# A change to a kernel

A Trainium2 kernel in raw Bass. Each change is traced through the code before it is run; then its result is given, and at the end why.

## The inputs

From the reference program:

~~~python
kernel_name = 'mk_vit_tower_d2_tok_img4096_r4_d197e6'
~~~

The reference program's inputs, by name, type and shape:

~~~text
x: float32 [32, 64, 64, 2]
L0_tok_A_abslog: float32 [64, 64]
L0_tok_A_phase: float32 [64, 64]
L0_attn_Wq: float32 [1024, 1024]
L0_attn_Wk: float32 [1024, 1024]
L0_attn_Wv: float32 [1024, 1024]
L0_attn_Wo: float32 [1024, 1024]
L0_ffn_w_idx: int32 [1024, 1024]
L0_ffn_absmax: float32 [16384]
L0_ffn_bias: float32 [1024]
L1_attn_W_in: float32 [4096, 1024]
L1_attn_conv_w: float32 [2048, 4]
L1_attn_conv_b: float32 [2048]
L1_attn_Wx: float32 [96, 2048]
L1_attn_dt_ln_w: float32 [64]
L1_attn_b_ln_w: float32 [16]
L1_attn_c_ln_w: float32 [16]
L1_attn_Wdt: float32 [2048, 64]
L1_attn_dt_bias: float32 [2048]
L1_attn_A: float32 [2048, 16]
L1_attn_D_param: float32 [2048]
L1_attn_W_out: float32 [1024, 2048]
L1_ffn_W_base: float32 [1024, 1024]
L1_ffn_b_base: float32 [1024]
L1_ffn_W_router: float32 [8, 1024]
L1_ffn_A: float32 [8, 16, 1024]
L1_ffn_B: float32 [8, 1024, 16]
~~~

## The kernel

This version passes the check below. Parts that the changes do not touch are left out, as marked.

~~~python
from contextlib import ExitStack
import numpy as np
import concourse.bass as bass
from concourse import mybir
F32 = mybir.dt.float32
F32R = mybir.dt.float32r
BF16 = mybir.dt.bfloat16
I32 = mybir.dt.int32
ALU = mybir.AluOpType
ACT = mybir.ActivationFunctionType
AXX = mybir.AxisListType.X
P = 128
NSEQ, S, E = 32, 64, 1024
NMODE = 64
KC = E // P
NB = 8
NBLK = NSEQ // NB
T = NB * S
DI = 2048
DC = DI // P
NST, RDT, TAPS = 16, 64, 4
PRM = RDT + 2 * NST
NEXP, RANK = 8, 16
LORA_SCALE = 2.0
PI = float(np.pi)
NF4 = [-1.0, -0.6961928009986877, -0.5250730514526367, -0.39491748809814453, -0.28444138169288635,
       -0.18477343022823334, -0.09105003625154495, 0.0, 0.07958029955625534, 0.16093020141124725,
       0.24611230194568634, 0.33791524171829224, 0.44070982933044434, 0.5626170039176941,
       0.7229568362236023, 1.0]
QKV0, WO0, FFN0, WIN0, GATE0, WOUT0, LA0, LB0, BASE0, NSTRIP = 0, 24, 32, 40, 56, 72, 88, 89, 90, 98
RAW = 2
SPL = 4
AHEAD = 3
G = NST // 2
# ... lines 35 to 42 stand in the diff
CCOL = {}
def constants():
    cols, at = [], 0
    def put(name, a):
        nonlocal at
        a = np.asarray(a, np.float32).reshape(P, -1)
        CCOL[name] = (at, a.shape[1])
        at += a.shape[1]
        cols.append(a)
    put("ident", np.eye(P))
    put("mean", np.full((P, P), 1.0 / E))
    inv = (1.0 / np.float32(10000.0) ** (np.arange(0, 64, 2, dtype=np.float32) / np.float32(64))).astype(np.float32)
    ang = (np.arange(S, dtype=np.float32)[None, :] * inv[:, None]).astype(np.float32)
    ang = np.tile(np.repeat(ang, 2, axis=0), (2, 1))
    put("cos", np.cos(ang.astype(np.float64)))
    put("sin", np.sin(ang.astype(np.float64)))
    q = np.arange(P)[:, None] % S
    put("causal", np.where(np.arange(S)[None, :] > q, -1e9, 0.0))
    rms = np.zeros((P, P))
    rms[0:RDT, 0:RDT] = 1.0 / RDT
    for a in (RDT, RDT + NST):
        rms[a:a + NST, a:a + NST] = 1.0 / NST
    put("rms", rms)
    put("over32", np.full((P, 32), 1.0 / 32))
    put("pick8", np.arange(P)[:, None] % 32 == np.arange(NEXP)[None, :])
    put("eps_ln", np.full((P, 1), 1e-5))
    put("eps_rms", np.full((P, 1), 1e-6))
    re, im = np.r_[np.ones(64), np.zeros(64)], np.r_[np.zeros(64), np.ones(64)]
    put("phase", np.stack([0.25 * re, 0.25 * im, np.full(P, 0.25), 0.5 * re, 0.5 * im], 1))
    put("phase_rad", np.stack([0.25 * re, 0.25 * im, np.full(P, 0.25), 0.5 * re, 0.5 * im], 1) * 2 * np.pi)
    put("half_pi", np.full((P, 1), np.pi / 2))
# ... lines 74 to 123 left out
def strip_use(i0, jj, n):
    return i0 // n + jj * (4 // n)
class Own:
    def __init__(self, eng, sem, start=0):
        self.eng, self.sem, self.start, self.n = eng, sem, start, 0
# ... lines 129 to 132 left out
def tower(nc, ins, out, nblk=NBLK, stop=9):
    with ExitStack() as ctx:
        def sem(name):
            return ctx.enter_context(nc.semaphore(name))
        def sb(name, shape, dt=F32, c=ctx):
            return c.enter_context(nc.sbuf_tensor("sb_" + name, shape, dt))
# ... lines 139 to 141 left out
        c_rows = nc.dram_tensor("c_rows", [NBLK, NQ, 1, NB * 4 * S], F32, kind="Internal").ap()
# ... lines 143 to 152 left out
        with ExitStack() as c:
# ... lines 154 to 161 left out
            hT = sb("hT", [P, NBLK, KC, NB, S], F32, c)
# ... lines 163 to 173 left out
            with ExitStack() as c2:
                low = sb("low", [P, 2, FG, 4, 32], F32, c2)
                low_im = sb("low_im", [P, FG, 4, 32], F32, c2)
                high_ = sb("high", [P, 2, 2, FG, NBLK, KC, NB], F32, c2)
        xs = sb("xs", [P, T])
        hs = xs
        with ExitStack() as c:
            cb_lo = sb("cb_lo", [P, 2, NB, 4, S], F32, c)
# ... lines 182 to 186 left out
        with ExitStack() as c:
# ... lines 188 to 192 left out
            rstd = sb("rstd", [P, T], F32, c)
            rcos = sb("rcos", [P, NB, S], F32, c)
            rsin = sb("rsin", [P, NB, S], F32, c)
            with ExitStack() as c2:
                qc = sb("qc", [P, T], F32, c2)
                qs = sb("qs", [P, T], F32, c2)
                kc = sb("kc", [P, T], F32, c2)
                ks = sb("ks", [P, T], F32, c2)
                vf = sb("vf", [P, T], F32, c2)
                vT = sb("vT", [P, T], F32, c2)
                sm = sb("sm", [P, NB, S], F32, c2)
                pT = sb("pT", [P, T], F32, c2)
                ao = sb("ao", [P, NB, S], F32, c2)
                smx = sb("smx", [P, 2, NB], F32, c2)
            with ExitStack() as c2:
                sq = sb("sq", [P, KC, T], F32, c2)
                tA = sb("tA", [P, T], F32, c2)
                tB = tA
                rt = sb("rt", [P, 8, 32], F32, c2)
        with ExitStack() as c:
            lb = [sb(f"lb{n}", [P, KC, P], F32R, c) for n in range(2)]
            wT = sb("wT", [P, T], F32, c)
            w16 = sb("w16", [P, T // P, P], F32, c)
            hwh = sb("hwh", [P, T], F32R, c)
            hwl = sb("hwl", [P, T], F32R, c)
        with ExitStack() as c:
            sb("over_lb", [P, 4, T], F32, c)
            cv = sb("cv", [P, 2, NB, S], F32, c)
        with ExitStack() as c:
            sb("over_x_and_r", [P, 5 * KC + 1, T], F32, c)
            gt = sb("gt", [P, 2, T], F32, c)
# ... lines 224 to 231 stand in the diff
            du = sb("du", [P, T], F32, c)
            spt = sb("spt", [P, 2, T], F32, c)
            dlt = sb("dlt", [P, 2, T], F32, c)
            wdt = sb("wdt", [RDT, 2, P], F32, c)
            dgD = sb("dgD", [P, 2, 64], F32, c)
        with ExitStack() as c:
            sb("over_ah", [P, KC, T], F32, c)
            yh = sb("yh", [P, DC, T], F32R, c)
            yl = sb("yl", [P, DC, T], F32R, c)
        psg = ctx.enter_context(nc.psum_tensor("psg", [P, 4, 512], F32))
        psx = ctx.enter_context(nc.psum_tensor("psx", [P, 4, 512], F32))
        s_cst = sem("s_cst")
        s_mode = sem("s_mode")
        s_x = sem("s_x")
        s_tab = sem("s_tab")
        s_tabA = sem("s_tabA")
        s_px = sem("s_px")
        s_modes = sem("s_modes")
        s_filt = sem("s_filt")
        s_hT = sem("s_hT")
        s_h0 = sem("s_h0")
        s_dqi = [sem(f"s_dqi{n}") for n in range(2)]
        s_dqw = [sem(f"s_dqw{n}") for n in range(2)]
        s_dq = sem("s_dq")
        s_dqf = sem("s_dqf")
        s_mka, s_mkd, s_away = sem("s_mka"), sem("s_mkd"), sem("s_away")
        s_useda, s_usedd = sem("s_useda"), sem("s_usedd")
        s_diag, s_keep = sem("s_diag"), sem("s_keep")
        s_dqa = [sem(f"s_dqa{n}") for n in range(2)]
        s_raw = [sem(f"s_raw{n}") for n in range(RAW)]
        s_wh, s_wl, s_strip = sem("s_wh"), sem("s_wl"), sem("s_strip")
        s_h = sem("s_h")
        s_out = sem("s_out")
        s_upd = sem("s_upd")
        s_mean, s_xc, s_sq, s_squ = sem("s_mean"), sem("s_xc"), sem("s_sq"), sem("s_squ")
        s_r0, s_xh, s_xl = sem("s_r0"), sem("s_xh"), sem("s_xl")
        s_rstd, s_rT, s_gr = sem("s_rstd"), sem("s_rT"), sem("s_gr")
        s_act = sem("s_act")
        s_qk, s_perm, s_rot, s_logit = sem("s_qk"), sem("s_perm"), sem("s_rot"), sem("s_logit")
        s_ein, s_exp, s_prob, s_ptm, s_ptc = sem("s_ein"), sem("s_exp"), sem("s_prob"), sem("s_ptm"), sem("s_ptc")
        s_vT, s_vtm = sem("s_vT"), sem("s_vtm")
        s_v, s_pv, s_ao, s_ah, s_al = sem("s_v"), sem("s_pv"), sem("s_ao"), sem("s_ah"), sem("s_al")
        s_conv, s_u, s_gt = sem("s_conv"), sem("s_u"), sem("s_gt")
        s_gst = [sem(f"s_gst{n}") for n in range(2)]
        s_gin = [sem(f"s_gin{n}") for n in range(2)]
        s_wdt = [sem(f"s_wdt{n}") for n in range(2)]
        s_prm, s_prms, s_prmA, s_xs = sem("s_prm"), sem("s_prms"), sem("s_prmA"), sem("s_xs")
        s_z = sem("s_z")
        s_crow, s_cb = sem("s_crow"), sem("s_cb")
        s_bt, s_dgB = sem("s_bt"), sem("s_dgB")
        s_tr, s_duT, s_ur = sem("s_tr"), sem("s_duT"), sem("s_ur")
        s_hst, s_hld = sem("s_hst"), sem("s_hld")
        s_part, s_fin, s_dlc = sem("s_part"), sem("s_fin"), sem("s_dlc")
        s_settle = sem("s_settle")
        s_own = {n: sem(f"s_own_{n}") for n in ("norm", "soft", "conv", "scale", "prm", "sp", "y", "route")}
        s_dm, s_sp, s_sp1, s_sp2, s_dlt = sem("s_dm"), sem("s_sp"), sem("s_sp1"), sem("s_sp2"), sem("s_dlt")
        s_pd = sem("s_pd")
        s_dA, s_w, s_scan, s_p, s_acc, s_y = sem("s_dA"), sem("s_w"), sem("s_scan"), sem("s_p"), sem("s_acc"), sem("s_y")
# ... lines 290 to 295 stand in the diff
        s_hs = sem("s_hs")
        s_rout, s_w16, s_wTm, s_wT, s_hw, s_hwh, s_hwl = (sem(n) for n in (
            "s_rout", "s_w16", "s_wTm", "s_wT", "s_hw", "s_hwh", "s_hwl"))
        s_rex = sem("s_rex")
        s_base = sem("s_base")
        s_xfree = sem("s_xfree")
        s_sqc, s_var, s_fm, s_fmc, s_lg = sem("s_sqc"), sem("s_var"), sem("s_fm"), sem("s_fmc"), sem("s_lg")
        CR_STRIP, CR_WL, CR_UPD, CR_CONV, CR_U, CR_GT = 1, 2, 4, 4, 2, 4
        CR_DM, CR_DLT, CR_SCAN, CR_Y = 2, 1, 2, 2
        block = ctx.enter_context(nc.Block())
        LNU = 4 * KC
        SCALES = 2 + 2 * KC
        UPDS = 4 * KC
        def strip_done(b, i):
            return b * NSTRIP + i + 1 + CR_STRIP
        def block_in(b, k):
            return u[:, k, :] if b else hT[:, 0, k, :, :].rearrange("p b s -> p (b s)")
        def slot(b, i):
            return (b * NSTRIP + i) % SPL
        def high(b, i):
            return lb[0][:, :, :] if i == LB0 else wh[:, slot(b, i), :, :]
        def rest(b, i):
            return lb[1][:, :, :] if i == LB0 else wl[:, slot(b, i), :, :]
        def settle(eng):
            eng.sem_inc(s_settle, 1)
        def loop(eng, n):
            settle(eng)
            return eng.Fori(0, n)
        def load_codes(eng, i):
            m, q = i // 2, i % 2
            for c in range(2):
# ... lines 327 to 329 left out
        def _(sp):
# ... lines 331 to 358 left out
            def strips(b, i0, n4, src, s0):
                with loop(sp, n4) as jj:
                    for q in range(4):
                        i = i0 + q
                        sp.wait_ge(s_wl, b * NSTRIP + jj * 4 + (i - RAW) + 1 + CR_WL)
                        sp.dma_start(raw[:, i % RAW, :, :].rearrange("p k c -> p (k c)"), src[jj * 4 + (s0 + q)]
                                     ).then_inc(s_raw[i % RAW], 16)
            def first_strips(b, i0=0, i1=4):
                for i in range(i0, i1):
# ... lines 368 to 370 left out
            for b in range(nblk):
# ... lines 372 to 382 left out
                if stop >= 4:
# ... lines 384 to 390 left out
                    for i in range(WOUT0, WOUT0 + 4):
# ... lines 392 to 411 left out
                    sp.wait_ge(s_p, (b + 1) * (DC * G - TAIL))
                    settle(sp)
                    sp.dma_start(h[:, :, :], h0[b]).then_inc(s_hld, 16)
                    strips(b, WOUT0 + 4, 3, ins["w"], WOUT0 + 4 - KC)
# ... lines 416 to 441 left out
        def _(pool):
            pool.sem_inc(s_out, 16)
            def split(b, i0, jj=0):
                i = b * NSTRIP + jj * 4 + i0
                pool.wait_ge(s_wh, i + 1)
                pool.tensor_tensor(rest(b, i0), raw[:, i0 % RAW, :, :],
                                   high(b, i0).bitcast(F32), ALU.subtract).then_inc(s_wl, 1)
            def splits(b, i0, i1):
                for i in range(i0, i1):
                    split(b, i)
            def split_loop(b, i0, n4):
                with loop(pool, n4) as jj:
                    for q in range(4):
                        split(b, i0 + q, jj)
            pool.sem_inc(s_wl, CR_WL)
            for b in range(nblk):
# ... lines 458 to 462 left out
                if stop >= 4:
                    split_loop(b, WIN0, 8)
                    splits(b, WOUT0, WOUT0 + AHEAD)
# ... lines 466 to 470 left out
                    for m in range(DC):
                        for g in range(G - TAIL if m == DC - 1 else G):
                            k, j = g // 2, g % 2
                            x = wst[:, (m * NQ + k) % RING, 4 * j:4 * j + 4, :, :].rearrange("p b n s -> p (b n s)")
                            cb = (cb_lo, cb_hi)[k // 2][:, k % 2, 4 * j:4 * j + 4, :, :].rearrange("p b n s -> p (b n s)")
                            pool.wait_ge(s_scan, b * DC * G + m * G + g + 1 + CR_SCAN)
# ... lines 477 to 481 left out
                    splits(b, WOUT0 + AHEAD, WOUT0 + 4)
                    split_loop(b, WOUT0 + 4, 3)
# ... lines 484 to 486 left out
        def _(act):
# ... lines 488 to 543 left out
            def split(b, i0, jj=0):
                act.wait_ge(s_raw[i0 % RAW], 16 * (b * (NSTRIP // RAW) + strip_use(i0, jj, RAW) + 1))
                if b or i0 >= SPL:
                    act.wait_ge(s_strip, strip_done(b, jj * 4 + (i0 - SPL)))
                A(high(b, i0), raw[:, i0 % RAW, :, :], ACT.Copy).then_inc(s_wh, 1)
# ... lines 549 to 566 left out
            for b in range(nblk):
                act.preload_act_table_set(LN_EXP)
                if stop >= 2:
# ... lines 570 to 600 left out
                    with loop(act, 2) as jj:
                        for q in range(4):
                            if stop >= 3:
                                split(b, WO0 + AHEAD + q, jj)
                            elif q < 1:
                                pass
# ... lines 607 to 609 left out
                if stop >= 3:
                    norm(b, 1)
                    if stop >= 4:
                        with loop(act, 2) as jj:
                            for q in range(4):
                                split(b, FFN0 + AHEAD + q, jj)
# ... lines 616 to 618 left out
                if stop >= 4:
# ... lines 620 to 622 left out
                    with loop(act, DC // 4) as jj:
                        for q in range(4):
                            m = jj * 4 + q
                            split(b, WIN0 + AHEAD + q, jj)
# ... lines 627 to 644 left out
                    def settled(m):
                        act.wait_ge(s_dlt, b * DC + m + 1 + CR_DLT)
                        A(dlt[:, m % 2, :], psg[:, 2, :], ACT.Copy).then_inc(s_dlc, 1)
                    def transposed(m):
                        act.wait_ge(s_tr, b * DC + m + 1)
                        if m >= 2:
                            act.wait_ge(s_ur, b * DC * G + (m - 1) * G)
# ... lines 652 to 666 left out
                    def decay(m, k):
                        act.wait_ge(s_dlc, b * DC + m + 1)
                        if m * NQ + k >= RING:
                            act.wait_ge(s_scan, b * DC * G + m * G + 2 * k + 2 - 2 * RING + CR_SCAN)
                        for n in range(4):
                            ins_ = A(dA[:, (m * NQ + k) % RING, :, n, 1:S], dlt[:, m % 2, :].rearrange("p (b s) -> p b s", b=NB)[:, :, 1:S],
# ... lines 673 to 682 left out
                    def c_store():
                        act.wait_ge(s_xs, b + 1)
                        for k in range(NQ):
                            act.dma_start(c_rows[b, k, 0].rearrange("(b n s) -> n b s", b=NB, n=4),
                                          xs[RDT + NST + 4 * k:RDT + NST + 4 * k + 4, :].rearrange("p (b s) -> p b s", b=NB)
                                          ).then_inc(s_crow, 16)
                    def c_spread(k):
                        act.wait_ge(s_crow, 16 * NQ * (b + 1))
                        act.wait_ge(s_hst, 16 * b + 16)
                        act.dma_start((cb_lo, cb_hi)[k // 2][:, k % 2, :, :, :].rearrange("p b n s -> p (b n s)"),
                                      c_rows[b, k].to_broadcast([P, NB * 4 * S])).then_inc(s_cb, 16)
                    def gate(m, x):
                        act.wait_ge(s_gr, b * DC + m + 1)
                        act.wait_ge(s_gst[m % 2], b * 16 * (DC // 2) + m // 2 * 16 + 16)
                        A(gt[:, m % 2, :], x, ACT.Silu).then_inc(s_gt, 1)
                        act.wait_ge(s_gt, b * DC + m + 1 + CR_GT)
                        settle(act)
                        act.dma_start(gates[b, m], gt[:, m % 2, :]).then_inc(s_gst[m % 2], 16)
                    for m in range(DC):
                        split(b, GATE0 + AHEAD + m)
                        if m < DC - 1:
                            gate(m, psg[:, m % 2, :])
                        if m == 1:
                            prm_square()
                        if m == 2:
                            act.preload_act_table_set(LN_EXP)
                            prm_root()
                        if m == 4:
                            c_store()
                        if m in (6, 8, 9, 11):
                            c_spread((6, 8, 9, 11).index(m))
                        if m == 7:
                            act.preload_act_table_set(LN_EXP)
                            soft(0)
                        if m == 9:
                            diagonal(0)
                        if m == 10:
                            settled(0)
                        if m == 11:
                            transposed(0)
# ... lines 723 to 734 stand in the diff
                        if m == 0:
                            act.wait_ge(s_z, b + 1)
                        decay(m, 2)
                        if m == 1:
                            for q in range(2):
                                act.wait_ge(s_gst[q], b * (16 * (DC // 2)) + 16 * (DC // 2) + 16)
                        if m >= 1:
                            parts(m - 1)
                        decay(m, 3)
                        if m == 0:
                            gate(DC - 1, gt[:, 1, :])
                            act.preload_act_table_set(LN_EXP)
                        if 1 <= m < DC - 1:
                            settled(m + 1)
                        if m < DC - 1:
                            decay(m + 1, 0)
                            transposed(m + 1)
                            decay(m + 1, 1)
                            if m % 2 == 1:
                                summed(m - 1)
                            diagonal(m + 1)
                    summed(DC - 2)
                    def y_high(ms):
                        for m in ms:
# ... lines 759 to 771 stand in the diff
                    norm(b, 3)
                    split(b, BASE0 + 2)
                    split(b, BASE0 + 3)
                    act.wait_ge(s_rex, 2 * b + 1)
                    A(rt[:, 5, 0:4], rt[:, 5, 0:4], ACT.Exp).then_inc(s_rex, 1)
                    split(b, BASE0 + 4)
                    act.wait_ge(s_wTm, b + 1)
                    A(wT[:, :], psx[:, 1, :], ACT.Copy).then_inc(s_wT, 1)
                    act.wait_ge(s_hw, b + 1)
                    A(hwh[:, :], wT[:, :], ACT.Copy).then_inc(s_hwh, 1)
                    if b + 1 < nblk:
                        mean_copy(b + 1)
                    for i in range(BASE0 + 5, NSTRIP):
                        split(b, i)
        @block.tensor
        def _(pe):
            mm = pe.matmul
            pe.wait_ge(s_mode, 80)
            pe.wait_ge(s_diag, 16)
            def dequant(i):
                q = i % 2
                if i >= 2:
                    pe.wait_ge(s_dq, i - 1)
                def codes(n, mask, first, last):
                    for part in range(PART0[n], PART0[n + 1]):
                        for r in range(2):
                            ins_ = mm(psx[64 * r:64 * r + 64, q, :], dg[:, part, :].bitcast(BF16), mask[:, r, :],
                                      start=(first and part == PART0[n]), stop=(last and part == PART0[n + 1] - 1))
                    return ins_
                for j in range(BY_DVE[i]):
                    at = DVE0[i] + j
# ... lines 803 to 807 left out
                    codes(BY_DVE[i] + j, mka[:, at % RING_ACT, :, :], False, j == BY_ACT[i] - 1).then_inc(s_useda, 1)
            def filters(g):
                pe.wait_ge(s_px, g + 1)
                for n in range(FG // 2):
                    at = g * FG // 2 + n
                    if at >= 4:
                        pe.wait_ge(s_hT, at - 3)
                    for e in range(2):
                        for part in range(2):
                            ins_ = mm(psg[:, at % 4, 256 * e:256 * e + 256], low[:, g % 2, 2 * n + e, :, :].rearrange("p a b -> p (a b)"),
                                      high_[:, g % 2, part, 2 * n + e, :, :, :].rearrange("p b k c -> p (b k c)"),
                                      start=(part == 0), stop=(part == 1))
                    ins_.then_inc(s_filt, 1)
            for i in range(EARLY):
                dequant(i)
            for g in range(S // FG):
                filters(g)
                for i in LATE[g]:
                    dequant(i)
            pe.wait_ge(s_cst, 16 * 6)
            pe.wait_ge(s_dq, HALVES)
            def strip(b, i0, jj, bank, X, Xl, start=True, stop_=True, k0=0, between=None):
                pe.wait_ge(s_wl, b * NSTRIP + jj * 4 + i0 + 1 + CR_WL)
                s_ = slot(b, i0)
                n = 0
                for w_, x_ in ((wh, X), (wl, X), (wh, Xl)):
                    for k in range(KC):
                        ins_ = mm(psg[:, bank, :], w_[:, s_, k, :], x_[:, k0 + k, :],
                                  start=start and n == 0, stop=stop_ and n == 3 * KC - 1)
                        n += 1
                        if n == KC + 4 and between:
# ... lines 839 to 844 stand in the diff
                        lambda k: pe.wait_ge(s_xl, b * LNU + L * KC + k + 1))
            def over_tiles(bank, weights, x, k):
                for c in range(4):
                    ins_ = mm(psx[32 * c:32 * c + 32, bank, :], weights(k + c), x(k + c), start=(k == 0), stop=(k == 4))
                return ins_
            def stat(b, L, k):
                if k % 4 == 3:
                    pe.wait_ge(s_sq, b * LNU + L * KC + k + 1)
                    over_tiles(1, lambda n: C("over32"), lambda n: sq[:, n, :], k - 3).then_inc(s_squ, 1)
            def variance(b, L):
                pe.wait_ge(s_sqc, 4 * b + L + 1)
                mm(psx[:, 1, :], C("mean"), tA[:, :], start=True, stop=True).then_inc(s_var, 1)
            def pair_of(b, i0, banks, X, Xl, ready):
                def highs(k):
                    ready[0](k)
                    for s in range(2):
                        for n, w_ in enumerate((wh, wl)):
                            mm(psg[:, banks[s], :], w_[:, slot(b, i0 + s), k, :], X[:, k, :], start=(k == 0 and n == 0), stop=False)
                def lows(s, ks):
                    for k in ks:
                        ready[1](k)
                        ins_ = mm(psg[:, banks[s], :], wh[:, slot(b, i0 + s), k, :], Xl[:, k, :], start=False, stop=(k == KC - 1))
                        if k == KC - 1:
                            ins_.then_inc(s_strip, 1)
                for s in range(2):
                    pe.wait_ge(s_wl, b * NSTRIP + i0 + s + 1 + CR_WL)
                return highs, lows
            def strip_pair(b, i0, banks, X, Xl, ready, L):
                highs, lows = pair_of(b, i0, banks, X, Xl, ready)
                for k in range(KC):
                    highs(k)
# ... lines 876 to 898 left out
            def out_rest(b, i0, p, X, Xl):
                for m in range(2, KC):
                    upd(b, 8 * p + m - 3)
                    strip(b, i0 + m % 4, m // 4, m % 4, X, Xl)
            def out_loop(b, i0, p, X, Xl, ready, L):
                upd(b, 8 * p + 1 - 3)
                strip_pair(b, i0, (0, 1), X, Xl, ready, L)
                out_rest(b, i0, p, X, Xl)
            for b in range(nblk):
                if stop >= 2:
# ... lines 909 to 917 left out
                    def weighted(j):
                        pe.wait_ge(s_ptc, b * KC + j)
                        settle(pe)
                        for par in range(2):
                            for bb in range(par, NB, 2):
# ... lines 923 to 929 left out
                    def logits(j):
# ... lines 931 to 934 left out
                        for bb in range(NB):
# ... lines 936 to 987 left out
                if stop >= 4:
# ... lines 989 to 1025 left out
                    def drives(m, g):
                        k, j = g // 2, g % 2
                        if g == 0:
                            pe.wait_ge(s_duT, b * DC + m + 1)
                        pe.wait_ge(s_scan, b * DC * G + m * G + g - 1 + CR_SCAN)
                        for e in range(2):
                            i = 2 * j + e
                            for c in range(2):
                                for r in range(2):
                                    r0 = 64 * r
                                    ins_ = mm(psx[64 * c:64 * c + 64, 2 * j + r, :].rearrange("p (a t e) -> p a t e", a=8, e=2)[:, :, :, e],
                                              duT[r0:r0 + 64, m % 2, i * P + 64 * c:i * P + 64 * c + 64],
                                              dgB[r0:r0 + 64, i, k, :, :, :], start=True, stop=True)
                        ins_.then_inc(s_ur, 1)
                    def sums(m, k, half):
                        if half == 0:
# ... lines 1042 to 1047 left out
                            else:
                                pe.wait_ge(s_p, b * (DC * G - TAIL) + m * G + 2 * k + 2)
                            settle(pe)
                        for c in range(2):
                            for r in range(2):
                                r0 = 64 * r
                                last = k == NQ - 1 and half == 1
                                ins_ = mm(psg[64 * c:64 * c + 64, r, :], C("fold")[r0:r0 + 64, :],
                                          wst[r0:r0 + 64, (m * NQ + k) % RING, :, 2 * half + c, :],
# ... lines 1057 to 1073 left out
                    def out_highs(m, bank, ks):
                        for k in ks:
                            i = WOUT0 + 2 * m + k // KC
                            if k in (YH_ORDER[0], YH_ORDER[KC]):
                                pe.wait_ge(s_wl, b * NSTRIP + i + 1 + CR_WL)
                            pe.wait_ge(s_yh, b * DC + YH_AT[k] + 1)
                            for n, w_ in enumerate((wh, wl)):
                                mm(psg[:, bank, :], w_[:, slot(b, i), k % KC, :], yh[:, k, :],
                                   start=(k == YH_ORDER[0] and n == 0), stop=False)
                    def out_lows(m, bank):
                        for k in range(DC):
                            pe.wait_ge(s_yl, b * DC + YL_AT[k] + 1)
                            ins_ = mm(psg[:, bank, :], wh[:, slot(b, WOUT0 + 2 * m + k // KC), k % KC, :], yl[:, k, :],
# ... lines 1087 to 1089 left out
                    def sums_due(step):
                        if step >= 0:
                            m, at = step // G, step % G
                            sums(m, at // 2, at % 2)
                    def prm_sums():
                        for m in range(DC):
                            pe.wait_ge(s_u, b * DC + m + 1 + CR_U)
                            ins_ = mm(psx[0:PRM, 0, :], wxT[:, m, :], u[:, m, :], start=(m == 0), stop=(m == DC - 1))
                        ins_.then_inc(s_prm, 1)
                    def prm_means():
                        pe.wait_ge(s_prms, b + 1)
                        mm(psx[0:PRM, 1, :], C("rms", 0, PRM)[0:PRM, :], sq[0:PRM, 0, :], start=True, stop=True).then_inc(s_prm, 1)
                    def b_columns():
                        pe.wait_ge(s_xs, b + 1)
                        for i in range(XT):
                            ins_ = pe.transpose(psg[:, 3, i * PRM:(i + 1) * PRM], tokens(xs[0:PRM, :], i),
                                                C("ident", 0, PRM)[0:PRM, :])
                        ins_.then_inc(s_bt, 1)
                    for m in range(DC):
                        if m < 2:
                            pe.wait_ge(s_conv, b * DC + DC - 4 + m + 1 + CR_CONV)
                        pe.wait_ge(s_gt, b * DC + m - 1 + CR_GT)
                        strip(b, GATE0 + m, 0, m % 2, xh, xl)
                        if m == 1:
                            prm_sums()
                        if m == 2:
                            prm_means()
                        if m == 5:
                            b_columns()
                        if m == 7:
                            delta(0)
                        if m == 10:
                            logarithm(0)
                        if m == 11:
                            transposes(0)
# ... lines 1125 to 1134 stand in the diff
                            if g == G - 1 and m < DC - 2:
                                delta(m + 2)
                            if g == G - 1 and m == DC - 1:
                                out_highs(0, 3, YH_ORDER[0:4])
                            sums_due(m * G + g - 3)
                            if g == 2 and 1 <= m < DC - 1:
                                logarithm(m + 1)
                            if g == 4 and m < DC - 1:
                                transposes(m + 1)
                            if g == 4 and m >= 1:
                                finals(m - 1, m < DC - 1)
                    sums_due(DC * G - 3)
                    out_highs(0, 3, YH_ORDER[4:5])
                    for step in range(DC * G - 2, DC * G):
                        sums_due(step)
                    out_highs(0, 3, YH_ORDER[5:8])
                    pe.wait_ge(s_yc, b * (DC // 2) + DC // 2)
                    finals(DC - 1, False)
                    out_highs(0, 3, YH_ORDER[8:16])
                    out_highs(1, 1, YH_ORDER)
                    out_lows(0, 3)
                    out_lows(1, 1)
                    settle(pe)
                    with pe.Fori(1, 4) as jj:
                        for q in range(2):
                            upd(b, 16 + jj * 2 + q - 1)
                            strip(b, WOUT0 + 2 * q, jj, q, yh, yl, True, False)
                            strip(b, WOUT0 + 2 * q + 1, jj, q, yh, yl, False, True, KC)
                if stop >= 5:
                    norm(b, 3)
                    upd(b, 24)
# ... lines 1166 to 1219 left out
        def _(v):
# ... lines 1221 to 1335 left out
            def powers(g):
# ... lines 1337 to 1342 left out
                for e in range(2):
                    for blk in range(NBLK):
                        tt(high_[:, g % 2, e, :, blk, :, :],
                           coef[:, e, a:z, blk * NB:(blk + 1) * NB].unsqueeze(2).to_broadcast([P, FG, KC, NB]),
                           tabs[:, e, a:z, 4:12].unsqueeze(3).to_broadcast([P, FG, KC, NB]), ALU.mult)
# ... lines 1348 to 1370 left out
            def norm(b, L):
# ... lines 1372 to 1389 left out
                if L == 0:
                    r = rstd[:, :].rearrange("p (b s) -> p b s", b=NB)
# ... lines 1392 to 1396 left out
            def hk(m):
                return h[:, m, :] if isinstance(m, int) else h[:, bass.ds(m, 1), :].rearrange("p o t -> p (o t)")
# ... lines 1399 to 1405 left out
            def add_loop(b, i0, which, L=None):
                if L is not None:
                    start_sum(b, L)
                for m in range(KC):
                    if True:
# ... lines 1411 to 1413 left out
                        else:
                            v.wait_ge(s_strip, strip_done(b, m + i0))
# ... lines 1416 to 1429 left out
            def over_b(name, lo=0, hi=P):
                return C(name)[lo:hi, :].unsqueeze(1).to_broadcast([hi - lo, NB, S])
            for b in range(nblk):
                if stop >= 2:
                    norm(b, 0)
                    for j in range(KC + 1):
                        if j >= 1:
# ... lines 1437 to 1440 left out
                            for e in range(2):
                                r = slice(64 * e, 64 * e + 64)
                                ins_ = tt(sm[r, :, :], psx[r, 2 + e, :].rearrange("p (b s) -> p b s", b=NB),
# ... lines 1444 to 1446 left out
                            tt(sm[:, :, :], sm[:, :, :], smx[:, 0, :].unsqueeze(2).to_broadcast([P, NB, S]),
# ... lines 1448 to 1451 left out
                            tt(sm[:, :, :], sm[:, :, :], smx[:, 1, :].unsqueeze(2).to_broadcast([P, NB, S]),
                               ALU.mult).then_inc(s_prob, 1)
                        if j < KC:
                            for t, (xcos, xsin) in enumerate(((qc, qs), (kc, ks))):
# ... lines 1456 to 1458 left out
                                src = psg[:, t, :].rearrange("p (b s) -> p b s", b=NB)
                                tt(xcos[:, :].rearrange("p (b s) -> p b s", b=NB), src, rcos[:, :, :], ALU.mult)
                                tt(xsin[:, :].rearrange("p (b s) -> p b s", b=NB), src, rsin[:, :, :], ALU.mult
# ... lines 1462 to 1497 left out
                if stop >= 4:
                    v.wait_ge(s_upd, b * UPDS + 16 + CR_UPD)
                    norm(b, 2)
                    with loop(v, DC // 4) as jj:
                        for q in range(4):
                            m = jj * 4 + q
                            own = Own(v, s_own["conv"], b * 4 * DC + m * 4)
                            x = psg[:, q, :].rearrange("p (b s) -> p b s", b=NB)
# ... lines 1506 to 1525 left out
                        v.wait_ge(s_ln, b * DC + m + 1)
                        if m >= 1:
                            v.wait_ge(s_tr, b * DC + m)
                        tt(du[:, :], x, u[:, m, :], ALU.mult).then_inc(s_dlt, 1)
                    def gated(m):
                        v.wait_ge(s_fin, b * DC + m + 1)
                        v.wait_ge(s_gin[m % 2], 16 * (b * (DC // 2) + m // 2 + 1))
                        tt(u[:, m, :], psg[:, 2, :], gin[:, m % 2, :], ALU.mult).then_inc(s_yo, 1)
                    def scan(m, g):
                        k, j = g // 2, g % 2
                        v.wait_ge(s_ur, b * DC * G + m * G + g + 1)
                        if j == 0:
                            v.wait_ge(s_dA, b * DC * NQ + m * NQ + k + 1)
                            if m * NQ + k >= RING:
                                v.wait_ge(s_acc, b * DC * NQ + m * NQ + k + 1 - RING)
                        x = (m * NQ + k) % RING
                        v.tensor_tensor_scan(wst[:, x, 4 * j:4 * j + 4, :, :].rearrange("p b n s -> p (b n s)"),
                                             dA[:, x, 4 * j:4 * j + 4, :, :].rearrange("p b n s -> p (b n s)"),
                                             psx[:, 2 * j:2 * j + 2, :].rearrange("p a t -> p (a t)"), 0.0,
                                             ALU.mult, ALU.add).then_inc(s_scan, 1)
                    def prm_norm():
                        v.wait_ge(s_prmA, b + 1)
                        own = Own(v, s_own["prm"], b * 4)
                        newton(own, psx[0:PRM, 1, :], C("eps_rms")[0:PRM, :], sq[0:PRM, 1, :], sq[0:PRM, 1, :])
                        stt(xs[0:PRM, :], psx[0:PRM, 0, :], lnw[0:PRM, :], sq[0:PRM, 1, :], ALU.mult, ALU.mult).then_inc(s_xs, 1)
                    def diagonals():
                        v.wait_ge(s_bt, b + 1)
                        for i in range(XT):
                            for e in range(2):
                                ins_ = tt(dgB[:, i, :, e, :, :],
                                          psg[:, 3, i * PRM + RDT:i * PRM + RDT + NST].rearrange("p (k n) -> p k n", n=4)
# ... lines 1557 to 1568 stand in the diff
                            prm_norm()
# ... lines 1570 to 1576 stand in the diff
                        if m == 13:
                            soft_sum(1)
                        if m == 14:
# ... lines 1580 to 1586 stand in the diff
                                drive_sum(m + 1)
                            if g == 6 and m >= 2 and m % 2 == 0:
                                gated(m - 1)
                    def product(g):
                        x = wst[:, (DC * NQ - 1) % RING, 4 * (g % 2):4 * (g % 2) + 4, :, :].rearrange("p b n s -> p (b n s)")
                        cb = cb_hi[:, 1, 4 * (g % 2):4 * (g % 2) + 4, :, :].rearrange("p b n s -> p (b n s)")
                        v.wait_ge(s_scan, b * DC * G + (DC - 1) * G + g + 1 + CR_SCAN)
                        tt(x, x, cb, ALU.mult).then_inc(s_pd, 1)
                    def y_low(ks):
                        for k in ks:
                            v.wait_ge(s_yh, b * DC + YH_AT[k] + 1)
                            tt(yl[:, k, :], u[:, k, :], yh[:, k, :].bitcast(F32), ALU.subtract).then_inc(s_yl, 1)
                    v.wait_ge(s_p, (b + 1) * (DC * G - TAIL))
                    for g in range(G - TAIL, G):
                        product(g)
                    y_low(YL_ORDER[0:4])
                    v.wait_ge(s_acc, (b + 1) * DC * NQ - 2)
                    y_low(YL_ORDER[4:8])
                    gated(DC - 1)
                    v.wait_ge(s_acc, (b + 1) * DC * NQ)
                    y_low(YL_ORDER[8:16])
                    start_sum(b, 3)
                    v.wait_ge(s_hld, 16 * b + 16)
                    for m in range(KC):
                        v.wait_ge(s_strip, strip_done(b, m * 2 + 1 + WOUT0))
                        tt(hk(m), hk(m), psg[:, m % 2 if m else 3, :], ALU.add).then_inc(s_upd, 1)
                        if m < KC - 1:
                            add_to_sum(b, 3, m)
                if stop >= 5:
                    v.wait_ge(s_upd, b * UPDS + 24 + CR_UPD)
                    norm(b, 3)
# ... lines 1618 to 1688 left out
def kernel(**inputs):
# ... lines 1690 to 1700 left out
    got = r.results[0]["out_0"].reshape(NBLK, P, KC, NB, S)
    return np.ascontiguousarray(got.transpose(0, 3, 4, 2, 1)).reshape(NSEQ, S, E)
~~~

## The check

Each version is built for the chip and then run in the instruction-level simulator with its race detector on. The run must end, and the outputs must be finite and agree with the reference within bounds. A version can fail by a data race, a semaphore race, a deadlock, NaN or inf, wrong values, a read of memory that it has not written, or a refusal by the build. The simulator fills memory that was never written with NaN and refuses most reads of bytes that still belong to an earlier tile.

## Change 1, to the kernel above

~~~diff
--- before.py
+++ after.py
@@ -35,8 +35,8 @@
 NQ = NST // 4
 XT = T // P
 RING = 3
-YH_ORDER = list(range(KC)) + [12, 13, 8, 9, 10, 11, 14, 15]
-YL_ORDER = [0, 1, 2, 3, 8, 9, 10, 11, 12, 13, 4, 5, 6, 7, 14, 15]
+YH_ORDER = list(range(DC))
+YL_ORDER = [0, 1, 2, 3, 8, 9, 10, 11, 4, 5, 6, 7, 12, 13, 14, 15]
 YH_AT = {k: n for n, k in enumerate(YH_ORDER)}
 YL_AT = {k: n for n, k in enumerate(YL_ORDER)}
 TAIL = 2
@@ -224,8 +224,8 @@
         with ExitStack() as c:
             cb_hi = sb("cb_hi", [P, 2, NB, 4, S], F32, c)
             dgB = sb("dgB", [P, XT, NQ, 2, 4, 32], F32, c)
-            dA = sb("dA", [P, RING, NB, 4, S], F32, c)
-            wst = sb("wst", [P, RING, NB, 4, S], F32, c)
+            ring = sb("ring", [P, RING, 2, NB, 4, S], F32, c)
+            dA, wst = ring[:, :, 0, :, :, :], ring[:, :, 1, :, :, :]
             twin = sb("twin", [P, 2, T], F32, c)
             gin = sb("gin", [P, 2, T], F32, c)
             duT = sb("duT", [P, 2, T], F32, c)
@@ -290,6 +290,7 @@
         s_dgD = sem("s_dgD")
         s_yc = sem("s_yc")
         s_zr = sem("s_zr")
+        s_xhfree = sem("s_xhfree")
         s_ln = sem("s_ln")
         s_yo = sem("s_yo")
         s_yh, s_yl = sem("s_yh"), sem("s_yl")
@@ -723,12 +724,13 @@
                         if m == 12:
                             act.preload_act_table_set(LN_EXP)
                             soft(1)
-                            act.wait_ge(s_zr, b + 1)
+                            act.wait_ge(s_zr, 2 * b + 1)
                             decay(0, 0)
                         if m == 14:
+                            settled(1)
                             act.preload_act_table_set(LN_EXP)
+                            act.wait_ge(s_zr, 2 * b + 2)
                             decay(0, 1)
-                            settled(1)
                     for m in range(DC):
                         if 1 <= m < DC - 1:
                             soft(m + 1)
@@ -759,13 +761,12 @@
                             act.wait_ge((s_y, s_yo)[m % 2], b * (DC // 2) + m // 2 + 1)
                             A(yh[:, m, :], u[:, m, :], ACT.Copy).then_inc(s_yh, 1)
                     act.wait_ge(s_ur, (b + 1) * DC * G)
-                    y_high(YH_ORDER[0:10])
+                    y_high(YH_ORDER[0:8])
                     act.wait_ge(s_scan, (b + 1) * DC * G + CR_SCAN)
-                    y_high(YH_ORDER[10:14])
+                    y_high(YH_ORDER[8:12])
                     split(b, WOUT0 + AHEAD)
-                    y_high(YH_ORDER[14:15])
                     parts(DC - 1)
-                    y_high(YH_ORDER[15:16])
+                    y_high(YH_ORDER[12:16])
                     for i in range(WOUT0 + AHEAD + 1, BASE0 + 2 if stop >= 5 else LA0):
                         split(b, i)
                 if stop >= 5:
@@ -839,6 +840,8 @@
                             between()
                         if n == 2 * KC and isinstance(jj, int) and i0 + 4 * jj == NSTRIP - 1:
                             ins_.then_inc(s_xfree, 1)
+                        if n == 2 * KC and isinstance(jj, int) and i0 + 4 * jj == WOUT0 - 1:
+                            ins_.then_inc(s_xhfree, 1)
                 return ins_.then_inc(s_strip, 1)
             def normed(b, L):
                 return (lambda k: pe.wait_ge(s_xh, b * LNU + L * KC + k + 1),
@@ -1125,10 +1128,13 @@
                             delta(1)
                         if m == 14:
                             logarithm(1)
-                    drives(0, 0)
+                            drives(0, 0)
+                            drives(0, 1)
                     for m in range(DC):
                         for g in range(G):
-                            if g < G - 1:
+                            if m == 0 and g == 0:
+                                pass
+                            elif g < G - 1:
                                 drives(m, g + 1)
                             elif m < DC - 1:
                                 drives(m + 1, 0)
@@ -1557,12 +1563,19 @@
                                           .unsqueeze(3).to_broadcast([P, NQ, 4, 32]),
                                           C("token", 32 * e, 32).unsqueeze(1).unsqueeze(1).to_broadcast([P, NQ, 4, 32]), ALU.mult)
                         ins_.then_inc(s_dgB, 1)
+                    def first_of(x):
+                        return dA[:, x, :, :, :].rearrange("p b n s -> p (b n) s")[:, :, 0:1]
                     for m in range(DC):
+                        if m == DC - 1:
+                            scan(0, 0)
+                            scan(0, 1)
+                            v.wait_ge(s_xhfree, b + 1)
+                            v.memset(first_of(1), 0.0).then_inc(s_zr, 1)
                         v.wait_ge(s_strip, strip_done(b, m + GATE0))
                         if m < DC - 1:
                             tt(psg[:, m % 2, :], psg[:, m % 2, :], rstd[:, :], ALU.mult).then_inc(s_gr, 1)
                         else:
-                            v.memset(dA[:, 2:RING, :, :, :].rearrange("p k b n s -> p (k b n) s")[:, :, 0:1], 0.0).then_inc(s_z, 1)
+                            v.memset(first_of(2), 0.0).then_inc(s_z, 1)
                             v.wait_ge(s_gst[1], b * 16 * (DC // 2) + m // 2 * 16 + 16)
                             tt(gt[:, 1, :], psg[:, m % 2, :], rstd[:, :], ALU.mult).then_inc(s_gr, 1)
                         if m == 3:
@@ -1570,7 +1583,7 @@
                         if m == 5:
                             diagonals()
                         if m == 9:
-                            v.memset(dA[:, 0:2, :, :, :].rearrange("p k b n s -> p (k b n) s")[:, :, 0:1], 0.0).then_inc(s_zr, 1)
+                            v.memset(first_of(0), 0.0).then_inc(s_zr, 1)
                             soft_sum(0)
                         if m == 10:
                             drive_sum(0)
@@ -1580,7 +1593,8 @@
                             drive_sum(1)
                     for m in range(DC):
                         for g in range(G):
-                            scan(m, g)
+                            if m or g >= 2:
+                                scan(m, g)
                             if g == 1 and 1 <= m < DC - 1:
                                 soft_sum(m + 1)
                             if g == 3 and 1 <= m < DC - 1:
~~~

### Trace

1. Hunks in order.
 - Orders: `YH_ORDER` becomes 0..15. `YL_ORDER` becomes 0-3, 8-11, 4-7, 12-15.
 - Buffers: `dA` and `wst` become views of `ring [P, RING, 2, NB, 4, S]`.
 - New semaphore `s_xhfree`.
 - ACT gate loop: `s_zr` is waited at 2b+1 and 2b+2; `settled(1)` precedes `decay(0, 1)`.
 - ACT tail: `y_high` is cut into 0-7, 8-11, and 12-15 after `parts(DC - 1)`.
 - PE `strip`: the matmul at n == 2*KC of strip WOUT0-1 increments `s_xhfree`.
 - PE: `drives(0, 0)` and `drives(0, 1)` move to gate m = 14 (psx banks 0-3).
 - DVE: `scan(0, 0)` and `scan(0, 1)` move ahead of the m = 15 strip wait. Three `first_of` memsets replace two.

2. Space and layout, in units of T floats (2048 B). One slot of dA or wst is 8*4*64 = 2048 floats = 4T. Old dA and wst take 12T + 12T, and ring takes 24T, so growth is zero. From the block's base: cb_hi 0-8, dgB 8-16, ring 16-40, twin from 40. New slots: dA0 16-20, wst0 20-24, dA1 24-28, wst1 28-32, dA2 32-36, wst2 36-40. With 8T of `over_ah`, yh is 8-24 and yl is 24-40, if the blocks share the base that their `over_` names imply.

3. Are the views legal? `ring[:, :, 0, :, :, :]` is [P, 3, 8, 4, 64]. Slicing one slot and half of NB leaves b, n, s contiguous, so `"p b n s -> p (b n s)"` still merges. `first_of(x)` merges b and n, with stride S, also regular. Operands start in the same partitions as before. Legal.

4. Which bytes are live in the gate phase? The old code wrote dgB (8-16) at m = 5, cb_hi (0-8) by m = 11, and dA0/dA1 (16-24) at m = 9, 12 and 14, while gate strips still read xh and xl. It held old dA2 (24-28) until the last gate strip. xh and xl are 8T each and must therefore fill 24-40. Their allocation lines are left out. The `s_xhfree` design fits xh at 24-32 and xl at 32-40. So slot 0 is free early, slot 1 lies on xh and slot 2 on xl.

5. Is xh free at the increment? `strip` runs (wh, X), (wl, X), (wh, Xl), and n becomes 16 right after the last X matmul. The increment sits on that matmul; the Trainium skill states that matmuls complete in program order. 71 = WOUT0-1 = GATE0+15 is called with jj = 0, an int. The WIN0 loop's strips end at 55, and the WOUT0 loop's jj is a register. One increment per b matches `v.wait_ge(s_xhfree, b + 1)`. dA1 is zeroed only then, and ACT overwrites it only after `s_zr` 2b+2. dA2 is zeroed after `strip_done(b, 71)`, which covers xl.

6. `s_zr` counts: b = 0 gives 1 at m = 9 and 2 at m = 15; b = 3 gives 7 and 8. All increments come from DVE, and the waits match. No ambiguity.

7. Does the m = 14/15 section deadlock?
 - ACT m = 14: gate(14), `settled(1)` waiting for `drive_sum(1)` (DVE m = 14), then the wait for `s_zr` 2b+2.
 - DVE m = 15: `scan(0, 0)` needs `s_ur` base+1 and `s_dA` base+1 (ACT m = 12); `scan(0, 1)` needs `s_ur` base+2; then `s_xhfree`.
 - PE m = 14: after strip 70 and `logarithm(1)`, `drives(0, 0)` needs `s_duT` base+1 from `transposed(0)` at ACT m = 11. `drives(0, 1)` needs `s_scan` base+0+CR_SCAN, which only earlier blocks supply. Then strip 71 needs gate(13) and its split: ACT split it at m = 12 (56+3+12 = 71), and Pool follows.
 Nothing on PE up to the 16th matmul of strip 71 needs ACT past its `s_zr` wait. No cycle closes.

8. Does moving `settled(1)` hurt? It writes `dlt[:, 1, :]` with Copy, which the Trainium skill lists among the functions present in every table set. `decay(0, 1)` reads `dlt[:, 0, :]`. Fine.

9. Are psx banks free at PE m = 14? psx 0 and 1 last served `prm_sums` and `prm_means`, read by DVE at m = 3; the chain `s_gr`, gate, `s_gt` orders that read before m = 14. Banks 2 and 3 have no printed gate-phase user. dgB was written by DVE at m = 5, behind the same chain. `drives(0, 2)` at loop g = 1 waits for base+1+CR_SCAN, so `scan(0, 0)` has left banks 0 and 1. The `pass` at m = 0, g = 0 prevents a second `drives(0, 1)`. `s_ur` stays at 128 per b.

10. `scan(0, 0)` now precedes the DVE read of psg bank 1 for gate 15. Can `sums(0, 0, 0)`, which writes psg 0 and 1, overtake that read, since `s_p` >= 2 no longer implies it? PE reaches `sums_due(0)` at g = 3, after `drives(0, 4)`, which waits for base+3+CR_SCAN, meaning `scan(0, 2)`. That scan follows the gate-15 `tt` on DVE. It also needs `decay(0, 1)`, which follows ACT's gate(14) read of bank 0. Both reads are ordered.

11. Ring middle trip: `decay(0, 3)` reuses slot 0 after base+2+CR_SCAN scans, so (0,0) and (0,1) are done. `scan(0, 2)` writes wst1 after strip 71. `decay(0, 2)` waits `s_z`. Element 0 of every dA slot stays zero, since decay writes 1:S. The skipped loop scans (m = 0, g < 2) are exactly the two moved.

12. Tail. The last quads 61, 62, 63 use slots 1, 2, 0. yh 0-7 lies on dgB: ACT waits for all `s_ur`. yh 8-11 lies on dA0: ACT waits for all `s_scan`. yh 12-15 lies on wst0, read by the last sums; ACT writes it after `parts(DC - 1)`. Its body is left out, but it is the step that feeds `finals` from m = 15's sums in psg, so it must follow the last sums matmul, and with it every earlier read of wst0.

13. yl 0-3 on dA1: DVE's own scans are done. yl 8-11 on dA2: quad 62 is scanned, and `s_yh` 9-12 comes from ACT before `parts`. yl 4-7 (wst1) and 12-15 (wst2) follow `s_acc` (b+1)*64. All are covered.

14. Does the tail hang? PE takes yh 0-3 and 4 between sums, and 5-7 after the last sums; ACT supplies eight after `s_ur` alone. ACT's yh 15 needs `gated(15)`, which needs `finals(15)`, fed by `parts(15)` ahead of yh 12. Of yh, DVE's yl 8-11 before `gated(15)` needs only yh 8-11. `YH_ORDER[KC]` is 8, so strip 73's `s_wl` wait still falls on its first use; the start flag is on k = 0. No cycle.

15. No fault is found. The riskiest new access is ACT's `decay(0, 1)` into dA1 while strip 71 still reads xl; `v.wait_ge(s_xhfree, b + 1)` before the memset closes it if xh lies at 24-32, as the design indicates. The second risk is yh 12-15 on wst0, closed by its place after `parts(DC - 1)`. The forecast is that the version will pass.

Verdict before the run: it passes the check (chance of passing: 83 in 100).

### Result

The version passed the check.

## Why change 1 passed

A near version failed with a data race:

~~~text
RaceCondition: Single-core race (core 0)
WRITE(sb_yh) without proper synchronization with prior op WRITE(sb_ring) which is DVE instruction #815, but this WRITE is only synchronized with DVE instructions through #814.
Prior Instruction I-33805 : DVE TensorScalarPtr wait:S[s_acc]>=61 out=[dt.float32@sb_ring_set+2048:[[12288, 128], [1, 1024]]] in=[dt.float32@sb_ring_set:[[12288, 128], [1, 1024]], 0, dt.float32@psx_set:[[2048, 128], [1, 1024]]] op0=AluOpType.mult reverse0=False op1=AluOpType.add reverse1=False apply_transpose=False is_tensor_scalar_addr=False is_scalar_tensor_tensor=True is_tensor_tensor_scan=True negate_second_output=False  update:S[s_scan]++1
[cut]
~~~

From that version to this one:

~~~diff
--- before.py
+++ after.py
@@ -36,6 +36,6 @@
 XT = T // P
 RING = 3
-YH_ORDER = list(range(KC)) + [12, 13, 8, 9, 10, 11, 14, 15]
-YL_ORDER = [0, 1, 2, 3, 8, 9, 10, 11, 12, 13, 4, 5, 6, 7, 14, 15]
+YH_ORDER = list(range(DC))
+YL_ORDER = [0, 1, 2, 3, 8, 9, 10, 11, 4, 5, 6, 7, 12, 13, 14, 15]
 YH_AT = {k: n for n, k in enumerate(YH_ORDER)}
 YL_AT = {k: n for n, k in enumerate(YL_ORDER)}
@@ -762,11 +762,10 @@
                             A(yh[:, m, :], u[:, m, :], ACT.Copy).then_inc(s_yh, 1)
                     act.wait_ge(s_ur, (b + 1) * DC * G)
-                    y_high(YH_ORDER[0:10])
+                    y_high(YH_ORDER[0:8])
                     act.wait_ge(s_scan, (b + 1) * DC * G + CR_SCAN)
-                    y_high(YH_ORDER[10:14])
+                    y_high(YH_ORDER[8:12])
                     split(b, WOUT0 + AHEAD)
-                    y_high(YH_ORDER[14:15])
                     parts(DC - 1)
-                    y_high(YH_ORDER[15:16])
+                    y_high(YH_ORDER[12:16])
                     for i in range(WOUT0 + AHEAD + 1, BASE0 + 2 if stop >= 5 else LA0):
                         split(b, i)
~~~

The easiest place to break was the tail, where ACT writes `yh` over the ring around the last scans. One T is 512 floats. In `ring`, slot 0 is `dA` then `wst`, 4T each. The message's scan writes `sb_ring_set+2048`, the first half of `wst` slot 0, reads `dA` slot 0 and waits `S[s_acc]>=61`. That is quad 63 (63+1-3 = 61), `scan(15, 6)` of the first block.

The near version ran `y_high(YH_ORDER[0:10])`, which includes tiles 12 and 13, after `act.wait_ge(s_ur, (b + 1) * DC * G)` and the per-tile `s_y` and `s_yo` waits, but before the wait for all of `s_scan`. The last `drives(15, 7)` waits for scans through `scan(15, 5)`, so `s_ur` leaves `scan(15, 6)` unordered, matching "only synchronized with DVE instructions through #814". With the blocks on one base, `yh` 12 and 13 lie on that half; the ACT write is likely tile 12, though the cut message does not name it. With separate `dA` and `wst`, those tiles lay on `dA` slot 1, last read by quad 61, which `s_ur` covers.

This version writes only 0 to 7 before the `s_scan` wait. It writes 8 to 11 after `act.wait_ge(s_scan, (b + 1) * DC * G + CR_SCAN)`, and 12 to 15 later still, after `parts(DC - 1)`. The rule, from the message: a write must be synchronized with another engine's earlier write to its bytes. Harm on a chip: not run.

The trace in hindsight. The forecast was right. Step 12 decided it: it put `yh` 12-15 on `wst` slot 0 and held them behind all scans and `parts(DC - 1)`; step 15 ranked that second. Step 7 has one false aside, "which only earlier blocks supply": for b = 0 there is no earlier block, and the wait is 0+0+1-1+2 = 2, which the `CR_SCAN` credit must meet. Step 14's "after `s_ur` alone" leaves out the per-tile `s_y` and `s_yo` waits in `y_high`. The verdict is untouched. Steps 2, 4 and 5 rest on left-out placement of `xh`, `xl` and the shared base; step 9 on unprinted psx users; steps 12 and 14 on the unprinted body of `parts`. The pass settles these for this run in the simulator; the near message agrees with the ring layout of step 2.

To carry over. When two overlaid buffers are interleaved into one, recompute which tile now lies on which slot, and check that each early write's wait covers the last access to that slot, since an order tuned to the old layout can be wrong.
